# A change to a kernel

A Trainium2 kernel in Tile for eight cores. Each change is traced through the code before it is run; then its result is given, and at the end why.

## The inputs

From the reference program:

~~~python
kernel_name = 'mk_prb_d2_jaxref_r8_9c1601'
~~~

The reference program's inputs, by name, type and shape, before any split over the cores:

~~~text
L0_attn_hidden_states: bfloat16 [2, 1024, 256]
L0_attn_q_w: bfloat16 [256, 256]
L0_attn_q_b: bfloat16 [256]
L0_attn_k_w: bfloat16 [256, 256]
L0_attn_k_b: bfloat16 [256]
L0_attn_v_w: bfloat16 [256, 256]
L0_attn_v_b: bfloat16 [256]
L0_attn_o_w: bfloat16 [256, 256]
L0_attn_o_b: bfloat16 [256]
L0_ffn_W_up: bfloat16 [1024, 256]
L0_ffn_W_gate: bfloat16 [1024, 256]
L0_ffn_W_down: bfloat16 [256, 1024]
L1_attn_q_w: bfloat16 [256, 256]
L1_attn_k_w: bfloat16 [256, 256]
L1_attn_v_w: bfloat16 [256, 256]
L1_attn_q_b: bfloat16 [256]
L1_attn_k_b: bfloat16 [256]
L1_attn_v_b: bfloat16 [256]
L1_attn_out_w: bfloat16 [256, 256]
L1_attn_out_b: bfloat16 [256]
L1_ffn_SU_ug: bfloat16 [256]
L1_ffn_SU_dp: bfloat16 [1024]
L1_ffn_Wscale_ug: bfloat16 [2048]
L1_ffn_Wscale_dp: bfloat16 [256]
L1_ffn_W_up: bfloat16 [1024, 256]
L1_ffn_W_gate: bfloat16 [1024, 256]
L1_ffn_W_down: bfloat16 [256, 1024]
~~~

## The kernel

This version passes the check below. Lines that stand in the diff are not repeated here, as marked.

~~~python
import ml_dtypes
import numpy as np
from concourse import mybir
import concourse.bass as bass
AF = mybir.ActivationFunctionType
OP = mybir.AluOpType
AX = mybir.AxisListType
BF = mybir.dt.bfloat16
F32 = mybir.dt.float32
ALL = ("core_a", "core_b", "hbm")
GROUPS = [list(range(8))]
def input_shard_spec():
    spec = {"L0_attn_hidden_states": ("core_a", ("core_b", "hbm"), None)}
    for n in ("L0_attn_q_w", "L0_attn_k_w", "L0_attn_v_w", "L0_attn_o_w",
              "L1_attn_q_w", "L1_attn_k_w", "L1_attn_v_w", "L1_attn_out_w",
              "L0_ffn_W_up", "L0_ffn_W_gate",
              "L1_ffn_W_up", "L1_ffn_W_gate", "L1_ffn_W_down"):
        spec[n] = (ALL, None)
    spec["L0_ffn_W_down"] = (None, ALL)
    spec["L1_ffn_Wscale_dp"] = (ALL,)
    return spec
def _hadamard(n):
    h = np.ones((1, 1), np.float32)
    while h.shape[0] < n:
        h = np.block([[h, h], [h, -h]])
    return h.astype(np.float32)
def kernel(tc, ins, outs):
    nc = tc.nc
    V, S, G, PE, SP = nc.vector, nc.scalar, nc.gpsimd, nc.tensor, nc.sync
    out = outs[0]
    of = out[:, :, :].flatten_outer_dims()
    p = np.arange(128)
    h128 = _hadamard(128)
    eye = np.eye(128, dtype=np.float32)
    blk = (p[:, None] // 16 == p[None, :] // 16).astype(np.float32)
    cst_a = nc.inline_tensor(np.concatenate([eye, -eye], 1).astype(ml_dtypes.bfloat16), name="cst_a")
    cst_b = nc.inline_tensor(np.concatenate([blk, h128, -h128], 1).astype(ml_dtypes.bfloat16), name="cst_b")
    inv = 1.0 / 10000.0 ** (np.arange(0, 16, 2, dtype=np.float32) / 16)
    ang = np.arange(1024, dtype=np.float32)[None, :] * inv[p % 8][:, None].astype(np.float32)
    sgn = np.where(p % 16 < 8, -1.0, 1.0)[:, None]
    rope = np.zeros((128, 4, 2, 256), np.float32)
    rope[:, :, 0, :] = np.cos(ang).reshape(128, 4, 256)
    rope[:, :, 1, :] = (np.sin(ang) * sgn).reshape(128, 4, 256)
    rope_d = nc.inline_tensor(rope.transpose(1, 0, 2, 3).copy(), name="rope_tab")
    ET = mybir.EngineType
    with tc.sbuf_pool(name="sb", bufs=1) as sb, \
            tc.manual_schedule(engines={ET.PE, ET.Activation, ET.DVE, ET.Pool, ET.SP}):
        def T(shape, dt, name):
            return sb.tile(shape, dt, name=name)
        def mm(o, l, r, first, last=False):
# ... lines 51 to 58 stand in the diff
        cctx = tc.collective(replica_groups=GROUPS, shared_outs=[t[:] for t in gat.values()], sems=len(gat))
        cc = cctx.__enter__()
        gsem = dict(zip(gat, cc.sems))
        def bcast(n, src, pat="R p f -> S p R f"):
            cc.remote_dma_broadcast_einops(gat[n][:], src, remote_sem=gsem[n], repeat=pat)
            cc.wait_inc(gsem[n], 16, acquire=[gat[n][:]])
        u0 = T([128, 3, 256], BF, "u0")
        SP.dma_start(out=u0[:, 0, :], in_=ins["L0_ffn_W_up"][:, :])
        SP.dma_start(out=u0[:, 1, :], in_=ins["L0_ffn_W_gate"][:, :])
        SP.dma_start(out=u0[:, 2, :].rearrange("p (t e) -> p t e", t=2),
                     in_=ins["L0_ffn_W_down"][:, :].rearrange("(t p) e -> p t e", p=128))
        ca = T([128, 256], BF, "ca")
        SP.dma_start(out=ca[:], in_=cst_a[:, :])
        wn0 = T([128, 256], BF, "wn0")
# ... lines 73 to 79 stand in the diff
        rowb = T([128, 8, 256], BF, "rowb")
        V.memset(rowb[:], 0.0)
        rows = {}
        for i, n in enumerate(("L0_attn_k_b", "L0_attn_v_b", "L0_attn_q_b", "L0_attn_o_b", "L1_attn_k_b",
                               "L1_attn_v_b", "L1_attn_q_b", "L1_attn_out_b")):
            rows[n] = rowb[:, i, :]
        def row_dma(n):
            SP.dma_start(out=rows[n][0:1, :], in_=ins[n][:].unsqueeze(0))
        wn1 = T([128, 256], BF, "wn1")
        for i, n in enumerate(("q", "k", "v", "out")):
            SP.dma_start(out=wn1[32 * i:32 * i + 32, :], in_=ins[f"L1_attn_{n}_w"][:, :])
        for n in ("L0_attn_k_b", "L0_attn_v_b", "L0_attn_q_b"):
            row_dma(n)
        pid_g = G.partition_id()
        brA = T([12, 128], BF, "brA")
        wsc = ins["L1_ffn_Wscale_ug"][:].rearrange("(a r p) -> a r p", a=2, r=8)
        G.dma_start(out=brA[0:2, :].unsqueeze(1), in_=wsc[:, bass.ds(pid_g, 1), :])
        u1 = T([128, 2, 256], BF, "u1")
        SP.dma_start(out=cbm[:], in_=cst_b[:, :])
        SP.dma_start(out=brA[2:4, :], in_=ins["L1_ffn_SU_ug"][:].rearrange("(t p) -> t p", t=2))
        SP.dma_start(out=brA[4:12, :], in_=ins["L1_ffn_SU_dp"][:].rearrange("(t p) -> t p", t=8))
        SP.dma_start(out=u1[:, 0, :], in_=ins["L1_ffn_W_up"][:, :])
        SP.dma_start(out=u1[:, 1, :], in_=ins["L1_ffn_W_gate"][:, :])
        for n in ("L0_attn_o_b", "L1_attn_k_b", "L1_attn_q_b", "L1_attn_v_b"):
            row_dma(n)
        pid_sp = SP.partition_id()
        cs = T([128, 2, 256], F32, "cs")
        pos = SP.snap(pid_sp % 4)
        SP.dma_start(out=cs[:].unsqueeze(0).rearrange("a p b c -> p a b c"),
                     in_=rope_d[bass.ds(pos, 1), :, :, :].rearrange("a p b c -> p a b c"))
        d1 = T([32, 1024], BF, "d1")
        SP.dma_start(out=d1[:], in_=ins["L1_ffn_W_down"][:, :])
        dsc = T([32, 1], BF, "dsc")
        SP.dma_start(out=dsc[:], in_=ins["L1_ffn_Wscale_dp"][:].unsqueeze(1))
        row_dma("L1_attn_out_b")
        wrm = T([128, 512], BF, "wrm")
        V.memset(wrm[:], 0.0)
        ones = T([128, 256], BF, "ones")
        V.memset(ones[:], 0.0)
        V.memset(ones[0:1, :], 1.0)
        rsw = T([128, 2, 256], BF, "rsw")
        V.memset(rsw[:], 0.0)
        onesf = T([128, 128], F32, "onesf")
        V.memset(onesf[:], 1.0)
        pwr = T([128, 2], F32, "pwr")
        V.memset(pwr[:], -0.5)
        epsc = T([128, 1], F32, "epsc")
# ... lines 127 to 146 stand in the diff
        ajunk = T([128, 3, 256], BF, "ajunk")
        for i in range(3):
            S.activation(ajunk[:, i, :], u0[:, i, :], AF.Abs, accum_out=asum[:, i:i + 1])
        easum = gat["easum"]
        bcast("easum", asum[:])
        def ln_stats(src, tag):
            mv = T([128, 2, 2], F32, f"mv{tag}")
            ve = T([128, 2], F32, f"ve{tag}")
            rs = T([128, 2], F32, f"rs{tag}")
            for t in range(2):
                st = T([128, 6], F32, f"st{tag}{t}")
                V.bn_stats(out=st[:], in_=src[:, t, :])
                V.bn_aggr(out=mv[:, t, :], in_=st[:])
                V.tensor_scalar(ve[:, t:t + 1], mv[:, t, 1:2], 1e-5, None, OP.add)
                G.tensor_tensor(rs[:, t:t + 1], ve[:, t:t + 1], pwr[:, 0:1], OP.pow)
            return mv, rs
# ... lines 163 to 169 stand in the diff
                    PE.transpose(pt[kt][:, t, :], xn[:, t, 128 * kt:128 * kt + 128], ident)
            S.copy(xt[:, 0, :], fl(pt[0][:]))
# ... lines 172 to 179 stand in the diff
        S.copy(wt0[:], fl(pw0[:]))
        e0 = gat["e0"]
# ... lines 182 to 188 stand in the diff
        V.tensor_reduce(tsum[:], pas[:].rearrange("p (r c) -> p c r", c=3), AX.X, OP.add)
        scl = T([128, 3], F32, "scl")
        V.tensor_scalar(scl[:], tsum[:], 1.0 / 262144.0, 1e-8, OP.mult, OP.add)
        thr = T([128, 2, 3], F32, "thr")
        V.tensor_scalar(thr[:, 0, :], scl[:], 0.5, None, OP.mult)
# ... lines 194 to 217 stand in the diff
        S.copy(wt1[:, :, 0:128], pw1[:])
        wsrc = pw1[:, :, 0:64].rearrange("p k (g a d) -> p k g a d", a=2, d=8)
        wsv = wt1[:, :, 128:192].rearrange("p k (g a d) -> p k g a d", a=2, d=8)
# ... lines 221 to 230 stand in the diff
            mm(pk[t][:], ones[:, 0:128], rows["L0_attn_k_b"], True)
            for kt in range(2):
                mm(pk[t][:], xt0[:, kt, 128 * t:128 * t + 128], e0v[:, kt, 1, :], False, kt == 1)
            S.activation(mk[:, t, :], pk[t][:], AF.Relu, scale=-1.0)
            S.activation(mk[:, t, :], mk[:, t, :], AF.Exp, scale=-1.0)
            V.scalar_tensor_tensor(kp[:, t, :], pk[t][:], 0.0, mk[:, t, :], OP.max, OP.add)
        for t in range(2):
            mm(pv0[:, t, :], ones[:, 0:128], rows["L0_attn_v_b"], t == 0)
# ... lines 239 to 260 stand in the diff
        V.tensor_copy(kvs[:, :, 16:17], pc[:, :, 128:129])
# ... lines 262 to 287 stand in the diff
        kbd = T([128, 2, 136], BF, "kbd")
        maskv = mask.rearrange("p (h e) -> p h e", h=8)
        for m in range(2):
# ... lines 291 to 313 stand in the diff
        wt3 = T([128, 2, 2, 128], BF, "wt3")
        for k2 in range(2):
            S.activation(wt3[:, :, k2, :], ph1[:, :, k2, :], AF.Copy, scale=su_ug[:, k2:k2 + 1])
# ... lines 317 to 359 stand in the diff
        ek = [gat["ek0"], gat["ek1"]]
        ev = gat["ev"]
        def proj(pp, mi, n, m):
            bs = (rows[n], rsw[:, 1 - mi, :])
            for j, mm_ in enumerate((mi, mi + 4)):
                mm(pp[:, j, :], bs[j][:, 128 * m:128 * m + 128], ones[:, :], j == 0)
                for kt in range(2):
                    mm(pp[:, j, :], e1v[:, kt, mm_, 128 * m:128 * m + 128], xt1[:, kt, :], False, kt == 1)
        def ropes(dst, pp, m):
            ra = sb.tile([128, 2, 256], F32, name="ra", tag="ra", bufs=2)
# ... lines 370 to 385 stand in the diff
                mm(pv[:, t, :], xt1[:, kt, 128 * t:128 * t + 128], e1v[:, kt, 2, :], False, kt == 1)
        vn = T([128, 2, 256], BF, "vn")
# ... lines 388 to 396 stand in the diff
        h1 = T([128, 8, 256], BF, "h1")
# ... lines 398 to 406 stand in the diff
            S.activation(fl(th1[:, 2 * h:2 * h + 2, :]), fl(pf[:]), AF.Tanh, scale=0.5)
            pgs.append(pf)
        def ffn1_silu(h):
            V.scalar_tensor_tensor(fl(gt1[:, 2 * h:2 * h + 2, :]), fl(th1[:, 2 * h:2 * h + 2, :]), 1.0, fl(pgs[h][:]), OP.add, OP.mult)
        kb = [T([128, 4, 2, 128], BF, f"kb{m}") for m in range(2)]
        def kcopy(m):
            V.tensor_copy(kb[m][:].rearrange("p r t c -> p r (t c)"), ek[m][:, bass.ds(b4, 4), :])
        def vcopy():
# ... lines 415 to 465 stand in the diff
            V.tensor_copy(wa[:], ph2[:])
            src, dst = wa, wb
            for g in (1, 2, 4):
                sv = src[:].rearrange("p (a b c) -> p a b c", b=2, c=32 * g)
                dv = dst[:].rearrange("p (a b c) -> p a b c", b=2, c=32 * g)
                V.tensor_tensor(dv[:, :, 0, :], sv[:, :, 0, :], sv[:, :, 1, :], OP.add)
                V.tensor_tensor(dv[:, :, 1, :], sv[:, :, 0, :], sv[:, :, 1, :], OP.subtract)
                src, dst = dst, src
            wt4 = T([128, 8, 32], BF, "wt4")
            V.tensor_tensor(wt4[:], src[:].rearrange("p (t c) -> p t c", t=8),
                            su_dp.unsqueeze(2).to_broadcast([128, 8, 32]), OP.mult)
            bcast("e3b", fl(wt4[:]))
        e3b = gat["e3b"]
        e3bv = e3b[:].rearrange("p r (t c) -> p r t c", t=8)
# ... lines 480 to 486 stand in the diff
            f = i - 1
            for t in range(2):
                mm(y1[:, t, :], h1[:, f, 128 * t:128 * t + 128], e3bv[:, :, f, :], False)
# ... lines 490 to 496 stand in the diff
                mm(pq1[0][:, j, :], e1v[:, kt, 4 * j, 128:256], xt1[:, kt, :], False, kt == 1)
            if j == 1:
# ... lines 499 to 566 stand in the diff
~~~

## The check

Each version is built for the chip and then run in the instruction-level simulator with its race detector on. The run must end, and the outputs must be finite and agree with the reference within bounds. A version can fail by a data race, a semaphore race, a deadlock, NaN or inf, wrong values, a read of memory that it has not written, or a refusal by the build. The simulator fills memory that was never written with NaN and refuses most reads of bytes that still belong to an earlier tile. Tile gives a tile its slot at its first write; tiles of one tag take their slots in the order in which the code first writes them, while other ready work may be reordered; a deadlock over slots is found when the kernel is built.

## Change 1, to the kernel above

~~~diff
--- before.py
+++ after.py
@@ -51,8 +51,8 @@
             PE.matmul(o, lhsT=l, rhs=r, start=first, stop=last, skip_group_check=True)
         def fl(ap):
             return ap.rearrange("p a b -> p (a b)")
-        gshape = {"easum": [128, 8, 3], "e0": [128, 8, 8, 32], "e2a": [128, 8, 512], "ekv": [128, 8, 34],
-                  "e2b": [128, 8, 256], "e1": [128, 12, 8, 32], "e3a": [128, 8, 512], "ek0": [128, 8, 256],
+        gshape = {"easum": [128, 8, 3], "e0": [128, 8, 8, 32], "e2u": [128, 8, 256], "e2g": [128, 8, 256],
+                  "ekv": [128, 8, 34], "e2b": [128, 8, 256], "e1": [128, 12, 8, 32], "e3a": [128, 8, 512], "ek0": [128, 8, 256],
                   "ev": [128, 8, 512], "ek1": [128, 8, 256], "e3b": [128, 8, 256], "fin0": [128, 8, 256],
                   "fin1": [128, 8, 256]}
         gat = {n: T(sh, F32 if n in ("easum", "ekv") else BF, n) for n, sh in gshape.items()}
@@ -73,7 +73,7 @@
         x = T([128, 2, 256], BF, "x")
         SP.dma_start(out=x[:], in_=ins["L0_attn_hidden_states"][0, :, :].rearrange("(t p) d -> p t d", p=128))
         for i, n in enumerate(("q", "k", "v", "o")):
-            G.dma_start(out=wn0[32 * i:32 * i + 32, :], in_=ins[f"L0_attn_{n}_w"][:, :])
+            (SP, SP, G, G)[i].dma_start(out=wn0[32 * i:32 * i + 32, :], in_=ins[f"L0_attn_{n}_w"][:, :])
         cbm = T([128, 384], BF, "cbm")
         ident, nident = ca[:, 0:128], ca[:, 128:256]
         mask, had, nhad = cbm[:, 0:128], cbm[:, 128:256], cbm[:, 256:384]
@@ -127,20 +127,18 @@
         V.memset(epsc[:], 1e-6)
         va = T([128, 2, 2, 130], BF, "va")
         V.memset(va[:, :, :, 128:130], 1.0)
-        vb = T([128, 8, 16, 18], BF, "vb")
-        V.memset(vb[:, :, :, 16:18], 1.0)
         pid_v = V.partition_id()
         b4 = V.snap((pid_v // 4) * 4)
         dum = T([128, 1], F32, "dum")
         S.activation(dum[:], epsc[:], AF.Exp)
         psa = tc.psum_pool(name="psa", bufs=1)
         pa = psa.__enter__()
-        def PA(shape, dt, name):
-            return pa.tile(shape, dt, name=name, tag="A", bufs=4)
-        def PB(shape, dt, name):
-            return pa.tile(shape, dt, name=name, tag="B", bufs=4)
+        nps = [0]
+        def PS(bank, shape, dt, name):
+            nps[0] += 1
+            return pa.tile(shape, dt, name=name, tag=f"p{nps[0]}", bufs=1, offset=2048 * bank)
         def warm(n, cols=512):
-            w = PA([128, 512], F32, "w")
+            w = PS(7, [128, 512], F32, "w")
             for _ in range(n):
                 mm(w[:, 0:cols], wrm[:, 0:128], wrm[:, 0:cols], True, True)
         asum = T([128, 3], F32, "asum")
@@ -163,7 +161,7 @@
         def ln_apply(src, mv, rs, tag):
             xn = T([128, 2, 256], BF, f"xn{tag}")
             xt = T([128, 2, 256], BF, f"xt{tag}")
-            pt = [PA([128, 2, 128], BF, f"pt{tag}{kt}") for kt in range(2)]
+            pt = [PS((3, 4)[kt], [128, 2, 128], BF, f"pt{tag}{kt}") for kt in range(2)]
             for t in range(2):
                 V.tensor_scalar(xn[:, t, :], src[:, t, :], mv[:, t, 0:1], rs[:, t:t + 1], OP.subtract, OP.mult)
                 for kt in range(2):
@@ -172,8 +170,7 @@
             V.tensor_copy(xt[:, 1, :], fl(pt[1][:]))
             return xt
         warm(8)
-        y0 = PB([128, 2, 256], F32, "y0")
-        pw0 = PA([128, 2, 128], BF, "pw0")
+        pw0 = PS(0, [128, 2, 128], BF, "pw0")
         for kt in range(2):
             PE.transpose(pw0[:, kt, :], wn0[:, 128 * kt:128 * kt + 128], ident)
         wt0 = T([128, 256], BF, "wt0")
@@ -182,7 +179,7 @@
         bcast("e0", wt0[:].rearrange("p (a c) -> p a c", c=32), "R p a c -> S p a R c")
         e0v = e0[:].rearrange("p (k m) r c -> p k m (r c)", k=2)
         mv0, rs0 = ln_stats(x, "0")
-        pas = PA([128, 24], F32, "pas")
+        pas = PS(1, [128, 24], F32, "pas")
         mm(pas[:], onesf[:], fl(easum[:]), True, True)
         warm(5)
         tsum = T([128, 3], F32, "tsum")
@@ -194,24 +191,25 @@
         V.tensor_scalar(thr[:, 1, :], scl[:], -0.5, None, OP.mult)
         hs0 = thr[:, 0, 0:1]
         tq = T([128, 3, 2, 256], BF, "tq")
-        wt2 = T([128, 768], BF, "wt2")
-        pw2 = [PA([128, 4, 128], F32, "pw2a"), PA([128, 2, 128], F32, "pw2b")]
-        def quant(i):
+        wt2 = T([128, 3, 256], BF, "wt2")
+        def quant(i, bank):
             V.tensor_scalar(tq[:, i, 0, :], u0[:, i, :], thr[:, 0, i:i + 1], None, OP.is_gt)
             V.tensor_scalar(tq[:, i, 1, :], u0[:, i, :], thr[:, 1, i:i + 1], None, OP.is_lt)
+            pw2 = PS(bank, [128, 2, 128], F32, "pw2")
             for h in range(2):
-                o = pw2[i // 2][:, 2 * (i % 2) + h, :]
-                mm(o, tq[:, i, 0, 128 * h:128 * h + 128], ident, i in (0, 2) and h == 0)
-                mm(o, tq[:, i, 1, 128 * h:128 * h + 128], nident, False, True)
-        quant(0)
-        quant(1)
-        S.copy(wt2[:, 0:512], fl(pw2[0][:]))
-        e2a, e2b = gat["e2a"], gat["e2b"]
-        bcast("e2a", wt2[:, 0:512])
-        e2av = e2a[:].rearrange("p r (i k c) -> p r i k c", i=2, k=2)
+                mm(pw2[:, h, :], tq[:, i, 0, 128 * h:128 * h + 128], ident, h == 0)
+                mm(pw2[:, h, :], tq[:, i, 1, 128 * h:128 * h + 128], nident, False, True)
+            S.copy(wt2[:, i, :], fl(pw2[:]))
+            bcast(("e2u", "e2g", "e2b")[i], wt2[:, i, :])
+        quant(0, 2)
         xt0 = ln_apply(x, mv0, rs0, "0")
-        warm(4)
-        pw1 = PA([128, 2, 128], BF, "pw1")
+        quant(1, 5)
+        e2 = [gat["e2u"][:].rearrange("p r (k c) -> p r k c", k=2), gat["e2g"][:].rearrange("p r (k c) -> p r k c", k=2)]
+        e2b = gat["e2b"]
+        vb = T([128, 8, 16, 32], BF, "vb")
+        V.memset(vb[:, :, :, 16:32], 0.0)
+        V.memset(vb[:, :, :, 16:17], 1.0)
+        pw1 = PS(0, [128, 2, 128], BF, "pw1")
         for kt in range(2):
             PE.transpose(pw1[:, kt, :], wn1[:, 128 * kt:128 * kt + 128], ident)
         wt1 = T([128, 2, 192], BF, "wt1")
@@ -221,10 +219,28 @@
         for a in range(2):
             S.copy(wsv[:, :, :, a, :], wsrc[:, :, :, 1 - a, :])
         e1 = gat["e1"]
-        bcast("e1", wt1[:].rearrange("p a (m c) -> p (a m) c", c=32), "R p a c -> S p a R c")
         e1v = e1[:].rearrange("p (k m) r c -> p k m (r c)", k=2)
-        pk = [PA([128, 256], F32, f"pk{t}") for t in range(2)]
-        pv0 = PB([128, 2, 256], F32, "pv0")
+        warm(2)
+        h0 = T([128, 8, 256], BF, "h0")
+        th = T([128, 4, 512], BF, "th")
+        ta = T([128, 4, 512], BF, "ta")
+        gg = T([128, 4, 512], BF, "gg")
+        def ffn0_mm(i, fp, bank):
+            pf = PS(bank, [128, 2, 256], F32, "pf")
+            for f in range(2):
+                for kt in range(2):
+                    mm(pf[:, f, :], e2[i][:, 2 * fp + f, kt, :], xt0[:, kt, :], kt == 0 and f == 0, kt == 1)
+            return pf
+        def ffn0_up(fp, bank):
+            pf = ffn0_mm(0, fp, bank)
+            S.activation(th[:, fp, :], fl(pf[:]), AF.Tanh, scale=hs0)
+            V.scalar_tensor_tensor(ta[:, fp, :], th[:, fp, :], 1.0, fl(pf[:]), OP.add, OP.mult)
+        def ffn0_gate(fp, bank, eng):
+            pf = ffn0_mm(1, fp, bank)
+            S.activation(gg[:, fp, :], fl(pf[:]), AF.Copy, scale=cprod[:])
+            eng.tensor_tensor(fl(h0[:, 2 * fp:2 * fp + 2, :]), ta[:, fp, :], gg[:, fp, :], OP.mult)
+        pk = [PS((1, 5)[t], [128, 256], F32, f"pk{t}") for t in range(2)]
+        pv0 = PS(3, [128, 2, 256], F32, "pv0")
         mk = T([128, 2, 256], F32, "mk")
         kp = T([128, 2, 256], BF, "kp")
         for t in range(2):
@@ -239,22 +255,11 @@
             for kt in range(2):
                 mm(pv0[:, t, :], xt0[:, kt, 128 * t:128 * t + 128], e0v[:, kt, 2, :], False, kt == 1)
         S.copy(va[:, :, :, 0:128], pv0[:].rearrange("p t (m c) -> p t m c", m=2))
-        pq = PB([128, 2, 256], F32, "pq")
-        for m in range(2):
-            mm(pq[:, m, :], rows["L0_attn_q_b"][:, 128 * m:128 * m + 128], ones[:, :], m == 0)
-            for kt in range(2):
-                mm(pq[:, m, :], e0v[:, kt, 0, 128 * m:128 * m + 128], xt0[:, kt, :], False, kt == 1)
-        quant(2)
-        S.copy(wt2[:, 512:768], fl(pw2[1][:]))
-        mq = T([128, 2, 256], F32, "mq")
-        qp = T([128, 2, 256], BF, "qp")
-        S.activation(mq[:], pq[:], AF.Relu, scale=-1.0)
-        S.activation(mq[:], mq[:], AF.Exp, scale=-1.0)
-        pc = PB([128, 2, 130], F32, "pc")
+        ffn0_up(0, 2)
+        pc = PS(1, [128, 2, 130], F32, "pc")
         for t in range(2):
             for m in range(2):
                 mm(pc[:, m, :], kp[:, t, 128 * m:128 * m + 128], va[:, t, m, :], m == 0 and t == 0, t == 1)
-        warm(6)
         kvm = T([128, 2, 128], F32, "kvm")
         V.tensor_tensor(kvm[:], pc[:, :, 0:128], mask.unsqueeze(1).to_broadcast([128, 2, 128]), OP.mult)
         kvs = T([128, 2, 17], F32, "kvs")
@@ -262,26 +267,23 @@
         V.tensor_reduce(kvs[:, :, 0:16], kvm[:].rearrange("p m (h e) -> p m e h", h=8), AX.X, OP.add)
         ekv = gat["ekv"]
         bcast("ekv", fl(kvs[:]))
-        V.scalar_tensor_tensor(fl(qp[:]), fl(pq[:]), 0.0, fl(mq[:]), OP.max, OP.add)
-        bcast("e2b", wt2[:, 512:768])
+        ffn0_up(1, 0)
         cprod = T([128, 1], F32, "cprod")
         V.tensor_scalar(cprod[:], scl[:, 0:1], scl[:, 1:2], scl[:, 2:3], OP.mult, OP.mult)
         V.tensor_scalar(cprod[:], cprod[:], 0.5, None, OP.mult)
-        h0 = T([128, 8, 256], BF, "h0")
-        def ffn0(fp):
-            pf = [PA([128, 2, 256], F32, f"pf{i}") for i in range(2)]
-            for i in range(2):
-                for f in range(2):
-                    for kt in range(2):
-                        mm(pf[i][:, f, :], e2av[:, 2 * fp + f, i, kt, :], xt0[:, kt, :], kt == 0 and f == 0, kt == 1)
-            th = sb.tile([128, 512], BF, name="th", tag="th", bufs=2)
-            gg = sb.tile([128, 512], BF, name="gg", tag="gg", bufs=2)
-            ta = sb.tile([128, 512], BF, name="ta", tag="ta", bufs=2)
-            S.activation(th[:], fl(pf[0][:]), AF.Tanh, scale=hs0)
-            S.activation(gg[:], fl(pf[1][:]), AF.Copy, scale=cprod[:])
-            V.scalar_tensor_tensor(ta[:], th[:], 1.0, fl(pf[0][:]), OP.add, OP.mult)
-            V.tensor_tensor(fl(h0[:, 2 * fp:2 * fp + 2, :]), ta[:], gg[:], OP.mult)
-        ffn0(0)
+        pq = PS(4, [128, 2, 256], F32, "pq")
+        for m in range(2):
+            mm(pq[:, m, :], rows["L0_attn_q_b"][:, 128 * m:128 * m + 128], ones[:, :], m == 0)
+            for kt in range(2):
+                mm(pq[:, m, :], e0v[:, kt, 0, 128 * m:128 * m + 128], xt0[:, kt, :], False, kt == 1)
+        mq = T([128, 2, 256], F32, "mq")
+        qp = T([128, 2, 256], BF, "qp")
+        S.activation(mq[:], pq[:], AF.Relu, scale=-1.0)
+        S.activation(mq[:], mq[:], AF.Exp, scale=-1.0)
+        V.scalar_tensor_tensor(fl(qp[:]), fl(pq[:]), 0.0, fl(mq[:]), OP.max, OP.add)
+        ffn0_up(2, 5)
+        quant(2, 7)
+        bcast("e1", wt1[:].rearrange("p a (m c) -> p (a m) c", c=32), "R p a c -> S p a R c")
         kvt = T([128, 34], F32, "kvt")
         V.tensor_reduce(kvt[:], ekv[:, bass.ds(b4, 4), :].rearrange("p r f -> p f r"), AX.X, OP.add)
         kvtv = kvt[:].rearrange("p (m f) -> p m f", m=2)
@@ -291,23 +293,71 @@
             V.tensor_scalar(kbd[:, m, 128:136], maskv[:, :, 0], kvtv[:, m, 16:17], None, OP.mult)
             V.tensor_tensor(kbd[:, m, 0:128].rearrange("p (h e) -> p h e", h=8), maskv,
                             kvtv[:, m, 0:16].unsqueeze(1).to_broadcast([128, 8, 16]), OP.mult)
-        pcb = PA([128, 12], BF, "pcb")
+        ffn0_gate(0, 2, G)
+        ffn0_up(3, 3)
+        an = T([128, 2, 256], BF, "an")
+        rz0 = T([128, 2, 2, 8], F32, "rz0")
+        pn = []
+        for t in range(2):
+            pn.append(PS((1, 4)[t], [128, 2, 136], F32, f"pn{t}"))
+            for m in range(2):
+                mm(pn[t][:, m, :], qp[:, m, 128 * t:128 * t + 128], kbd[:, m, :], m == 0, True)
+        ffn0_gate(1, 0, G)
+        for t in range(2):
+            V.tensor_scalar(rz0[:, t, :, :], pn[t][:, :, 128:136], 1e-6, None, OP.add)
+        for t in range(2):
+            V.reciprocal(rz0[:, t, :, :], rz0[:, t, :, :])
+        for t in range(2):
+            for m in range(2):
+                V.tensor_tensor(an[:, t, 128 * m:128 * m + 128].rearrange("p (h e) -> p h e", h=8),
+                                pn[t][:, m, 0:128].rearrange("p (h e) -> p h e", h=8),
+                                rz0[:, t, m, :].unsqueeze(2).to_broadcast([128, 8, 16]), OP.mult)
+        ffn0_gate(2, 2, V)
+        y0 = PS(6, [128, 2, 256], F32, "y0")
+        for t in range(2):
+            mm(y0[:, t, :], ones[:, 0:128], rows["L0_attn_o_b"], t == 0)
+            mm(y0[:, t, :], ident, x[:, t, :], False)
+        pat = PS(1, [128, 2, 256], BF, "pat")
+        for t in range(2):
+            for m in range(2):
+                PE.transpose(pat[:, m, 128 * t:128 * t + 128], an[:, t, 128 * m:128 * m + 128], ident)
+        ffn0_gate(3, 5, V)
+        at0 = T([128, 2, 256], BF, "at0")
+        S.copy(at0[:], pat[:])
+        for f in range(4):
+            for t in range(2):
+                mm(y0[:, t, :], h0[:, f, 128 * t:128 * t + 128], e2b[:, f, :], False)
+        for t in range(2):
+            for m in range(2):
+                mm(y0[:, t, :], at0[:, m, 128 * t:128 * t + 128], e0v[:, m, 3, :], False)
+        for f in range(4, 8):
+            for t in range(2):
+                mm(y0[:, t, :], h0[:, f, 128 * t:128 * t + 128], e2b[:, f, :], False, f == 7)
+        pcb = PS(7, [128, 12], BF, "pcb")
         PE.transpose(pcb[:], brA[:], ident[0:12, 0:12])
         cb = T([128, 12], F32, "cb")
         S.copy(cb[:], pcb[:])
         su_ug, su_dp = cb[:, 2:4], cb[:, 4:12]
         du = T([128, 2, 128], BF, "du")
         for i in range(2):
-            V.tensor_scalar(du[:, i, :], ident, cb[:, i:i + 1], (1.0 / 32.0, 1.0 / 16.0)[i], OP.mult, OP.mult)
-        pu1 = PA([128, 4, 128], F32, "pu1")
+            G.tensor_scalar(du[:, i, :], ident, cb[:, i:i + 1], (1.0 / 32.0, 1.0 / 16.0)[i], OP.mult, OP.mult)
+        for i, n in enumerate(("L1_attn_k_b", "L1_attn_q_b")):
+            for a in range(2):
+                G.tensor_copy(rsw[0:1, i, :].rearrange("p (g a d) -> p g a d", a=2, d=8)[:, :, a, :],
+                              rows[n][0:1, :].rearrange("p (g a d) -> p g a d", a=2, d=8)[:, :, 1 - a, :])
+        par = T([128, 2], F32, "par")
+        pm = mask.rearrange("p (a b) -> p a b", b=32)
+        mv1, rs1 = ln_stats(y0, "1")
+        for e in range(2):
+            V.tensor_reduce(par[:, e:e + 1], pm[:, :, 16 * e:16 * e + 1].rearrange("p a b -> p (a b)"), AX.X, OP.max)
+        pu1 = PS(0, [128, 4, 128], F32, "pu1")
         for i in range(2):
             for kt in range(2):
                 mm(pu1[:, 2 * i + kt, :], u1[:, i, 128 * kt:128 * kt + 128], du[:, i, :], i == 0 and kt == 0, True)
         ut = T([128, 4, 128], BF, "ut")
         S.copy(ut[:], pu1[:])
         utv = ut[:].rearrange("p (i k) c -> p i k c", i=2)
-        ffn0(1)
-        ph1 = PB([128, 2, 2, 128], F32, "ph1")
+        ph1 = PS(2, [128, 2, 2, 128], F32, "ph1")
         for k2 in range(2):
             for kt in range(2):
                 mm(ph1[:, :, k2, :], nhad if (k2 == 1 and kt == 1) else had, utv[:, :, kt, :], k2 == 0 and kt == 0, kt == 1)
@@ -317,43 +367,8 @@
         e3a = gat["e3a"]
         e3av = e3a[:].rearrange("p r (i k c) -> p r i k c", i=2, k=2)
         bcast("e3a", wt3[:].rearrange("p a b c -> p (a b c)"))
-        an = T([128, 2, 256], BF, "an")
-        rz0 = T([128, 2, 2, 8], F32, "rz0")
-        pn = []
-        for t in range(2):
-            pn.append(PB([128, 2, 136], F32, f"pn{t}"))
-            for m in range(2):
-                mm(pn[t][:, m, :], qp[:, m, 128 * t:128 * t + 128], kbd[:, m, :], m == 0, True)
-        for t in range(2):
-            V.tensor_scalar(rz0[:, t, :, :], pn[t][:, :, 128:136], 1e-6, None, OP.add)
-            V.reciprocal(rz0[:, t, :, :], rz0[:, t, :, :])
-        for t in range(2):
-            for m in range(2):
-                V.tensor_tensor(an[:, t, 128 * m:128 * m + 128].rearrange("p (h e) -> p h e", h=8),
-                                pn[t][:, m, 0:128].rearrange("p (h e) -> p h e", h=8),
-                                rz0[:, t, m, :].unsqueeze(2).to_broadcast([128, 8, 16]), OP.mult)
-        ffn0(2)
-        pat = PB([128, 2, 256], BF, "pat")
-        for t in range(2):
-            for m in range(2):
-                PE.transpose(pat[:, m, 128 * t:128 * t + 128], an[:, t, 128 * m:128 * m + 128], ident)
-        at0 = T([128, 2, 256], BF, "at0")
-        S.copy(at0[:], pat[:])
-        ffn0(3)
-        for t in range(2):
-            mm(y0[:, t, :], ones[:, 0:128], rows["L0_attn_o_b"], t == 0)
-            mm(y0[:, t, :], ident, x[:, t, :], False)
-            for m in range(2):
-                mm(y0[:, t, :], at0[:, m, 128 * t:128 * t + 128], e0v[:, m, 3, :], False)
-        for i, n in enumerate(("L1_attn_k_b", "L1_attn_q_b")):
-            for a in range(2):
-                G.tensor_copy(rsw[0:1, i, :].rearrange("p (g a d) -> p g a d", a=2, d=8)[:, :, a, :],
-                              rows[n][0:1, :].rearrange("p (g a d) -> p g a d", a=2, d=8)[:, :, 1 - a, :])
-        for f in range(8):
-            for t in range(2):
-                mm(y0[:, t, :], h0[:, f, 128 * t:128 * t + 128], e2b[:, f, :], False, f == 7)
-        warm(10)
-        mv1, rs1 = ln_stats(y0, "1")
+        x1 = T([128, 2, 256], F32, "x1")
+        warm(4)
         xt1 = ln_apply(y0, mv1, rs1, "1")
         kT = T([128, 2, 256], BF, "kT")
         qT = T([128, 2, 256], BF, "qT")
@@ -370,16 +385,15 @@
             V.tensor_tensor(ra[:], pp[:], cs[:], OP.mult)
             V.tensor_tensor(dst[:, m, :], ra[:, 0, :], ra[:, 1, :], OP.add)
         qm = T([128, 2, 2, 2, 128], BF, "qm")
-        par = T([128, 2], F32, "par")
-        pm = mask.rearrange("p (a b) -> p a b", b=32)
         def qmask(m):
             for e in range(2):
                 V.tensor_scalar(qm[:, m, :, e, :], qT[:, m, :].rearrange("p (t c) -> p t c", t=2), par[:, e:e + 1], None, OP.mult)
-        pk0 = PA([128, 2, 256], F32, "pk0")
+        S.copy(x1[:], y0[:])
+        pk0 = PS(0, [128, 2, 256], F32, "pk0")
         proj(pk0, 1, "L1_attn_k_b", 0)
         ropes(kT, pk0, 0)
         bcast("ek0", kT[:, 0, :])
-        pv = PB([128, 2, 256], F32, "pv")
+        pv = PS(1, [128, 2, 256], F32, "pv")
         for t in range(2):
             mm(pv[:, t, :], ones[:, 0:128], rows["L1_attn_v_b"], t == 0)
             for kt in range(2):
@@ -388,9 +402,7 @@
         S.copy(vn[:], pv[:])
         ev = gat["ev"]
         bcast("ev", fl(vn[:]))
-        for e in range(2):
-            V.tensor_reduce(par[:, e:e + 1], pm[:, :, 16 * e:16 * e + 1].rearrange("p a b -> p (a b)"), AX.X, OP.max)
-        pq0 = PA([128, 2, 256], F32, "pq0")
+        pq0 = PS(2, [128, 2, 256], F32, "pq0")
         proj(pq0, 0, "L1_attn_q_b", 0)
         ropes(qT, pq0, 0)
         qmask(0)
@@ -398,9 +410,8 @@
         th1 = T([128, 8, 256], BF, "th1")
         gt1 = T([128, 8, 256], BF, "gt1")
         pgs = []
-        x1 = T([128, 2, 256], F32, "x1")
-        def ffn1_gate(h, pool):
-            pf = pool([128, 2, 256], F32, "pg")
+        def ffn1_gate(h, bank):
+            pf = PS(bank, [128, 2, 256], F32, "pg")
             for f in range(2):
                 for kt in range(2):
                     mm(pf[:, f, :], e3av[:, 2 * h + f, 1, kt, :], xt1[:, kt, :], kt == 0 and f == 0, kt == 1)
@@ -415,51 +426,39 @@
             for t in range(2):
                 V.tensor_copy(vb[:].rearrange("p (r t) h c -> p r t h c", t=2)[:, :, t, :, 0:16],
                               ev[:, bass.ds(b4, 4), 256 * t:256 * t + 256].rearrange("p r (h c) -> p r h c", h=16))
-        ffn1_gate(0, PA)
-        ffn1_gate(1, PA)
+        ffn1_gate(0, 3)
+        ffn1_gate(1, 6)
         ffn1_silu(0)
         kcopy(0)
         ffn1_silu(1)
-        pk1 = PB([128, 2, 256], F32, "pk1")
+        pk1 = PS(4, [128, 2, 256], F32, "pk1")
         proj(pk1, 1, "L1_attn_k_b", 1)
-        ffn1_gate(2, PB)
-        ffn1_gate(3, PB)
-        V.tensor_copy(x1[:], y0[:])
+        ffn1_gate(2, 5)
+        ffn1_gate(3, 7)
         ropes(kT, pk1, 1)
         bcast("ek1", kT[:, 1, :])
-        ffn1_silu(2)
-        ffn1_silu(3)
-        vcopy()
-        psa.__exit__(None, None, None)
-        psb = tc.psum_pool(name="psb", bufs=1)
-        ps = psb.__enter__()
-        def PS_S(shape, dt, name):
-            return ps.tile(shape, dt, name=name, tag="S", bufs=2)
-        def PS_O(shape, dt, name):
-            return ps.tile(shape, dt, name=name, tag="O", bufs=2)
-        def PS_M(shape, dt, name):
-            return ps.tile(shape, dt, name=name, tag="M", bufs=1)
         y1 = None
         pus = [None] * 4
         def ffn1_up(f):
             h = f // 2
             if f % 2 == 0:
-                pus[h] = PS_M([128, 2, 256], F32, "pu")
+                pus[h] = PS(7, [128, 2, 256], F32, "pu")
             for kt in range(2):
                 mm(pus[h][:, f % 2, :], e3av[:, f, 0, kt, :], xt1[:, kt, :], kt == 0 and f % 2 == 0, kt == 1)
             if f % 2 == 1:
                 V.tensor_tensor(h1[:, 2 * h:2 * h + 2, :], gt1[:, 2 * h:2 * h + 2, :], pus[h][:], OP.mult)
+        dt_ = T([128, 256], BF, "dt_")
         def down_weights():
             dscf = T([32, 1], F32, "dscf")
             V.tensor_scalar(dscf[:], dsc[:], 1.0 / 32.0, None, OP.mult)
             d1s = T([32, 1024], BF, "d1s")
             V.tensor_scalar(d1s[:], d1[:], dscf[:], None, OP.mult)
-            pd1 = PS_M([128, 8, 32], BF, "pd1")
+            pd1 = PS(7, [128, 8, 32], BF, "pd1")
             for t in range(8):
                 PE.transpose(pd1[:, t, :], d1s[:, 128 * t:128 * t + 128], ident[0:32, 0:32])
-            dt_ = T([128, 256], BF, "dt_")
             V.tensor_copy(dt_[:], fl(pd1[:]))
-            ph2 = PS_M([128, 256], F32, "ph2")
+        def down_hadamard():
+            ph2 = PS(7, [128, 256], F32, "ph2")
             mm(ph2[:], had, dt_[:], True, True)
             wa = T([128, 256], F32, "wa")
             wb = T([128, 256], F32, "wb")
@@ -480,7 +479,7 @@
         def ffn1_down(i):
             nonlocal y1
             if i == 0:
-                y1 = ps.tile([128, 2, 256], F32, name="y1", tag="Y", bufs=1)
+                y1 = PS(6, [128, 2, 256], F32, "y1")
                 for t in range(2):
                     mm(y1[:, t, :], ones[:, 0:128], rows["L1_attn_out_b"], t == 0)
                 return
@@ -490,7 +489,7 @@
         pq1 = [None]
         def q1(j):
             if j == 0:
-                pq1[0] = PS_M([128, 2, 256], F32, "pq1")
+                pq1[0] = PS(7, [128, 2, 256], F32, "pq1")
             bs = (rows["L1_attn_q_b"], rsw[:, 1, :])
             mm(pq1[0][:, j, :], bs[j][:, 128:256], ones[:, :], j == 0)
             for kt in range(2):
@@ -499,68 +498,88 @@
                 ropes(qT, pq1[0], 1)
                 qmask(1)
                 kcopy(1)
-        side = {1: lambda: q1(0), 2: lambda: q1(1)}
-        for f in range(8):
-            side[4 + f] = lambda f=f: ffn1_up(f)
-        side[12] = down_weights
-        for i in range(9):
-            side[20 + i] = lambda i=i: ffn1_down(i)
         fin = [gat["fin0"], gat["fin1"]]
-        def scores(qt, m, jp, kp2):
-            s = PS_S([128, 2, 2, 256], F32, "s")
+        chunks = [(qt, m, jp, kp2) for qt in range(2) for m in range(2) for jp in range(2) for kp2 in range(4)]
+        prs = [None] * 32
+        po = {}
+        def scores(ci):
+            qt, m, jp, kp2 = chunks[ci]
+            s = PS(2 * (ci % 2), [128, 2, 2, 256], F32, "s")
             for kt in range(2):
                 for j in range(2):
                     r0 = 32 * (2 * jp + j)
                     mm(s[:, j, kt, :], kb[m][r0:r0 + 32, kp2, kt, :],
                        qm[r0:r0 + 32, m, qt, :, :].rearrange("p a b -> p (a b)"), kt == 0, True)
-            pr = sb.tile([128, 2, 2, 2, 128], BF, name="pr", tag="pr", bufs=6)
-            S.activation(pr[:].rearrange("p a b c d -> p (a b c d)"),
+            prs[ci] = sb.tile([128, 2, 2, 2, 128], BF, name="pr", tag="pr", bufs=7)
+            S.activation(prs[ci][:].rearrange("p a b c d -> p (a b c d)"),
                          s[:].rearrange("p a b c -> p (a b c)"), AF.Exp, scale=0.25)
-            return pr
-        def values(po, pr, m, jp, kp2, first):
-            for j in range(2):
-                for e in range(2):
-                    hd = 8 * m + 2 * (2 * jp + j) + e
-                    for kt in range(2):
-                        mm(po[:, hd, :], pr[:, j, kt, e, :], vb[:, 2 * kp2 + kt, hd, 0:17], first, kp2 == 3 and kt == 1)
-                        first = False
-        def finish(qt, po):
-            rz = T([128, 16], F32, f"rz{qt}")
-            V.reciprocal(rz[:], po[:, :, 16])
-            on = T([128, 16, 16], BF, f"on{qt}")
-            V.tensor_tensor(on[:], po[:, :, 0:16], rz[:].unsqueeze(2).to_broadcast([128, 16, 16]), OP.mult)
-            pot = PS_M([128, 2, 128], BF, f"pot")
-            onf = fl(on[:])
-            for m in range(2):
-                PE.transpose(pot[:, m, :], onf[:, 128 * m:128 * m + 128], ident)
-            ot = T([128, 2, 128], BF, f"ot{qt}")
-            V.tensor_copy(ot[:], pot[:])
-            for m in range(2):
-                mm(y1[:, qt, :], ot[:, m, :], e1v[:, m, 3, :], False, m == 1)
+        def values(ci):
+            qt, m, jp, kp2 = chunks[ci]
+            if jp == 0 and kp2 == 0:
+                po[qt, m] = PS(4 + m, [128, 2, 128], F32, "po")
+            for kt in range(2):
+                for j in range(2):
+                    for e in range(2):
+                        c = 2 * j + e
+                        mm(po[qt, m][32 * c:32 * c + 32, jp, :], vb[:, 2 * kp2 + kt, 8 * m + 4 * jp + c, :],
+                           prs[ci][:, j, kt, e, :], jp == 0 and kp2 == 0 and kt == 0, kp2 == 3 and kt == 1)
+        ost = {}
+        def norm_a(qt, m):
+            o = T([128, 2, 128], BF, f"oT{qt}{m}")
+            (S.copy if qt == 1 and m == 1 else V.tensor_copy)(o[:], po[qt, m][:])
+            ost[qt, m] = o
+        def norm_b(qt, m):
+            pt = PS(4 + m, [128, 2, 4, 32], BF, "pto")
+            for g in range(2):
+                PE.transpose(pt[:, g, :, :].rearrange("p a b -> p (a b)"), ost[qt, m][:, g, :], ident)
+            rz = T([128, 2, 4], F32, f"rz{qt}{m}")
+            V.reciprocal(rz[:], pt[:, :, :, 16])
+            on = T([128, 2, 4, 16], BF, f"on{qt}{m}")
+            V.tensor_tensor(on[:], pt[:, :, :, 0:16], rz[:].unsqueeze(3).to_broadcast([128, 2, 4, 16]), OP.mult)
+            ost[qt, m] = on
+        def norm_c(qt, m):
+            pt = PS(4 + m, [128, 128], BF, "ptc")
+            PE.transpose(pt[:], ost[qt, m][:].rearrange("p a b c -> p (a b c)"), ident)
+            ot = T([128, 128], BF, f"ot{qt}{m}")
+            V.tensor_copy(ot[:], pt[:])
+            ost[qt, m] = ot
+        def norm_d(qt, m):
+            mm(y1[:, qt, :], ost[qt, m][:], e1v[:, m, 3, :], False, m == 1)
+        def store(qt):
             res = T([128, 256], BF, f"res{qt}")
             V.tensor_tensor(res[:], y1[:, qt, :], x1[:, qt, :], OP.add)
             bcast(f"fin{qt}", res[:])
             SP.dma_start(out=of.rearrange("(r t p) d -> t p r d", t=2, p=128)[qt], in_=fin[qt][:])
-        chunks = [(qt, m, jp, kp2) for qt in range(2) for m in range(2) for jp in range(2) for kp2 in range(4)]
-        pos_ = [None, None]
-        prs = []
-        LAG = 3
-        def late(i):
-            qt, m, jp, kp2 = chunks[i]
-            first = pos_[qt] is None
-            if first:
-                pos_[qt] = PS_O([128, 16, 17], F32, "po")
-            values(pos_[qt], prs[i], m, jp, kp2, first)
-        for ci, c in enumerate(chunks):
-            prs.append(scores(*c))
+        side = {i: [] for i in range(32)}
+        side[1].append(lambda: ffn1_silu(2))
+        side[2].append(lambda: ffn1_silu(3))
+        side[3].append(lambda: q1(0))
+        side[4].append(lambda: q1(1))
+        for f in range(8):
+            side[5 + f].append(lambda f=f: ffn1_up(f))
+        side[14].append(down_weights)
+        side[15].append(down_hadamard)
+        for i in range(9):
+            side[18 + i].append(lambda i=i: ffn1_down(i))
+        LAG = 4
+        for k, (qt, m) in enumerate(((0, 0), (0, 1), (1, 0))):
+            c0 = 8 * k + 7 + LAG
+            for d, fn in ((0, norm_a), (1, norm_b), (2, norm_c)):
+                side[c0 + d].append(lambda fn=fn, qt=qt, m=m: fn(qt, m))
+        side[27] += [lambda: norm_d(0, 0), lambda: norm_d(0, 1), lambda: store(0)]
+        side[29].append(lambda: norm_d(1, 0))
+        for ci in range(32):
+            scores(ci)
+            if ci == 3:
+                vcopy()
             if ci >= LAG:
-                late(ci - LAG)
-            if ci in side:
-                side[ci]()
-            if ci == 28:
-                finish(0, pos_[0])
-        for i in range(LAG):
-            late(32 - LAG + i)
-        finish(1, pos_[1])
-        psb.__exit__(None, None, None)
+                values(ci - LAG)
+            for fn in side[ci]:
+                fn()
+        for ci in range(32 - LAG, 32):
+            values(ci)
+        for fn in (norm_a, norm_b, norm_c, norm_d):
+            fn(1, 1)
+        store(1)
+        psa.__exit__(None, None, None)
         cctx.__exit__(None, None, None)
~~~

### Trace

1. Hunks in order.
- `gshape`: `e2a` becomes `e2u` and `e2g`, `[128, 8, 256]` each. `gat` goes from 13 to 14 entries, and so does `sems`.
- `wn0`: the q and k loads move to SP; v and o stay on G.
- `vb` moves and widens to `[128, 8, 16, 32]`. PSUM tags A and B give way to `PS(bank, ...)`, one tag per tile at `offset=2048 * bank`.
- `ln_apply`, `pw0`, `pas`, `quant` and `pw1` get fixed banks. `quant` now copies and broadcasts each matrix.
- ffn0 splits into `ffn0_up` and `ffn0_gate`, two gates multiplying on G. `pq`, `pn`, `pat`, `y0`, `pcb`, `du`, `rsw` and `par` are reordered. `e1` is broadcast later.
- Layer 1 gets fixed banks, and `x1` is copied by S. The second PSUM pool goes.
- Attention values come out transposed in 32-partition strips. `norm_a` to `norm_d` and `store` replace `finish`. LAG is 4 and `pr` bufs is 7.

2. Renamed broadcast. `bcast(("e2u", "e2g", "e2b")[i], wt2[:, i, :])` sends 256 columns, and each destination is `[128, 8, 256]`. Column order is (h, 128). `e2` reads it as `(k c)` with k=2, the order `e2av` had within i. `e2b[:, f, :]` still gets the third matrix. Each name has its own `gsem[n]`, used once with `wait_inc(..., 16)`, so no semaphore is shared between transfers. Sizes and names agree.

3. `wn0`. Four writes cover partitions 0-31, 32-63, 64-95 and 96-127, on two issuing engines. They are disjoint. The transpose into `pw0` reads the whole tile, so it depends on all four.

4. Do two live tiles share a bank in layer 0? Uses per bank, in code order:
- 0: `pw0`, `pw1`, up(1), gate(1), `pu1`.
- 1: `pas`, `pk0`, `pc`, `pn0`, `pat`.
- 2: `pw2`(0), up(0), gate(0), gate(2), `ph1`.
- 3: `pt0`, `pv0`, up(3), then layer 1's `pt1` of kt 0.
- 4: `pt` of kt 1, `pq`, `pn1`, then layer 1's `pt` of kt 1.
- 5: `pw2`(1), `pk1`, up(2), gate(3).
- 6: `y0`.
- 7: warm tiles, `pw2`(2), `pcb`, warm.
Each last read is written before the next tile's first write. For example, `kvs` and `kvm` read `pc` before `pn0`, and the `an` products read `pn[0]` before `pat`. `qp` reads `pq` before `pn1`. No overlap found.

5. Layer 1 up to the scores. `pk0` is in 0, `pv` in 1, `pq0` in 2 and gate(0) in 3. Gate(1) is in 6, `pk1` in 4, gate(2) in 5 and gate(3) in 7. Bank 6 held `y0`; its last read is `S.copy(x1[:], y0[:])`, printed before `ffn1_gate(1, 6)`. `ffn1_silu(0)` and `(1)` free 3 and 6 before the scores.

6. Scores. `s` is 2·2·256·4 = 4096 bytes, two banks. Even ci takes banks 0-1 and odd ci takes 2-3. At ci=0 and 1 the old holders have been read by `ropes`, `S.copy(vn...)` and silu(0). At ci=2 the write must wait for activation 0, which needs only the scores of ci=0. Row groups j=0 and j=1 write different banks, which the PSUM rule on row tiles requires.

7. Bank 7 in the loop. silu(3) runs at ci=2, `q1(0)` opens the bank at 3, and `ropes` reads it at 4. `ffn1_up` pairs occupy 5-6, 7-8, 9-10 and 11-12, each closed by its product. `pd1` is at 14 and `ph2` at 15. `dt_`, now outside, is written at 14 and read at 15. Bank 6 gets `y1` at 18.

8. Banks 4 and 5. `po[0,0]` is opened by values(0) at ci=4 and ended by values(7) at 11. `side[11]` runs after it, so `norm_a` sees the finished sum. `pto` comes at 12 and `ptc` at 13. `po[1,0]` opens at 20 in bank 4. `po[0,1]` opens at 12 in bank 5, silu(2) having run at 1, and ends at 19, with norms at 19-21. `po[1,0]` ends at 27, with norms at 27-29. `po[1,1]` opens at 28 in bank 5. All are disjoint in time. `side[29]` holds `norm_c(1,0)` before `norm_d(1,0)`, because the norm loop appends first.

9. Does one strip's start clear another's sum? Output is `po[qt, m][32 * c:32 * c + 32, jp, :]`, with start at `jp == 0 and kp2 == 0 and kt == 0`. Four starts come in one bank, c=0..3, each on its own 32 partitions. By the Trainium skill on PSUM, the start clears the bank only in the quadrants written, so c=1 leaves c=0 alone. For jp=1 no start is given; those columns' bits are clear, so the first write overwrites. The next seven add. Chunk order completes kp2 0..3 of jp 0, then jp 1. The sums are right.

10. Is that operand legal? `vb[:, 2 * kp2 + kt, 8 * m + 4 * jp + c, :]` is `[128, 32]`, so M=32. Output starts are 0, 32, 64 or 96, the allowed column-tile starts. The moving operand is `[128, 128]`. All use the full row span, so no two row tiles race; different column tiles may share a bank.

11. Who writes `vb` 16:32? `V.memset(..., 16:32, 0.0)` then `16:17` to 1.0. `vcopy` at ci=3 fills 0:16, and values(0) is at ci=4. Hence all 128 partitions of `po` are finite, row 16 of each strip being the denominator.

12. Head order. hd = 8m+4jp+2j+e equals the old 8m+2(2jp+j)+e. The transpose gives `[q, g, c, 32]`. Index 16 is inverted and 0:16 multiplied. Flattening (g c d) gives 128 columns in head order, matching `e1v[:, m, 3, :]`. Rounding the unnormalised sum and denominator to bf16 adds some tenths of a percent, which is small beside the residual but is a cost in accuracy.

13. `y1`. The start is only on t=0's bias; t=1 finds clear bits. `norm_d(0,1)` ends row 0 at ci=27, after `ffn1_down(8)` at 26. `store(0)` reads `y1[:, 0, :]`, and PE writes `y1[:, 1, :]` at 29 in the same bank. This would collide if unordered, but both go through one tile, whose same-bank accesses by two engines are serialised.

14. Slots of `pr`. At ci the live ones are ci-4 to ci, five of seven. No wait on a future value arises.

15. G operands. `eng.tensor_tensor` takes `ta`, `gg` and `h0`; `du` takes `ident` and `cb`. All are in SBUF, so GpSimd's ban on PSUM is kept. `cprod` is assigned before the first `ffn0_gate`. `th`, `ta` and `gg` have four separate slices, so gates running late find their own data.

16. Cycle between engines? Each broadcast needs only earlier work (`wt1` is ready long before `e1` is sent), and `e1v` is first read in `proj`. Every PE wait points at earlier V, S, G or SP code. No backward edge is seen.

17. New SBUF is about 3.5 KiB for `vb`, 6 for `th`/`ta`/`gg`, 2 for `pr` and some 4 for the norm tiles. The `gat` buffers come to about 60 KiB, and the other printed tiles do not bring the sum near 208 KiB.

18. Weighing. No fault was found in the lifetimes, the start flags or the operand rules. The riskiest access is the strip-wise accumulation into one bank, closed by `jp == 0 and kp2 == 0 and kt == 0` per quadrant. What remains is how the builder treats overlapping explicit offsets, and the bf16 denominator. The forecast is a pass.

Verdict before the run: it passes the check (chance of passing: 79 in 100).

### Result

The version passed the check.

## Why change 1 passed

A near version deadlocked:

~~~text
concourse.bass_interp.DeadlockException: Deadlock detected!
Tile pq1_621 (needed by I-622, InstMatmult from kernel.py::51) is waiting for a slot of tag 'p45' of pool 'psa' (bufs=1); live tiles on the bytes of that tag's free slots: pg_595.
If tiles on the same bytes must be live at the same time, give one of them other bytes, for example with offset= or a larger ring window.
Core 0, ins I-623, InstMatmult from kernel.py::51 deadlocked waiting for instruction I-622, InstMatmult from kernel.py::51 to start in instruction I-623
Core 0, ins I-624, InstMatmult from kernel.py::51 deadlocked waiting for instruction I-623, InstMatmult from kernel.py::51 to start in instruction I-624
[cut]
~~~

From that version to this one:

~~~diff
--- before.py
+++ after.py
@@ -552,10 +552,12 @@
             SP.dma_start(out=of.rearrange("(r t p) d -> t p r d", t=2, p=128)[qt], in_=fin[qt][:])
         side = {i: [] for i in range(32)}
-        side[1] += [lambda: q1(0), lambda: ffn1_silu(2)]
-        side[2] += [lambda: q1(1), lambda: ffn1_silu(3)]
+        side[1].append(lambda: ffn1_silu(2))
+        side[2].append(lambda: ffn1_silu(3))
+        side[3].append(lambda: q1(0))
+        side[4].append(lambda: q1(1))
         for f in range(8):
-            side[4 + f].append(lambda f=f: ffn1_up(f))
-        side[13].append(down_weights)
-        side[14].append(down_hadamard)
+            side[5 + f].append(lambda f=f: ffn1_up(f))
+        side[14].append(down_weights)
+        side[15].append(down_hadamard)
         for i in range(9):
             side[18 + i].append(lambda i=i: ffn1_down(i))
~~~

The easiest place to break was bank 7. Under `manual_schedule` with `PS(bank, ...)`, every tile on that bank takes the same 2048 bytes with one slot, so a new tile can be written only once the old tile's last read is done, and that read must not stand in its engine's order behind work that needs the new tile.

`ffn1_gate(3, 7)` leaves `pg` in bank 7, and `ffn1_silu(3)` reads it through `pgs[h]`. `q1(0)` then opens `pq1` in the same bank. The passing version puts `ffn1_silu(3)` in `side[2]` and `q1(0)` in `side[3]`, so the read comes first.

The near version has `side[1] += [lambda: q1(0), lambda: ffn1_silu(2)]` and `ffn1_silu(3)` only in `side[2]`, behind `q1(1)`, whose `ropes` reads `pq1` on V, the engine of `ffn1_silu(3)`. The first matmul of `pq1` needs bytes that `pg` still holds for a later reader. The message says this: `pq1_621` waits for a slot of tag `'p45'` while `pg_595` is live. That this `pg` is the h=3 one follows from its bank: the tiles of `ffn1_gate(0, 3)`, `(1, 6)` and `(2, 5)` lie on other bytes. The rule comes from the message and the code's order.

The moves to `side[5 + f]`, `side[14]` and `side[15]` shift `ffn1_up` and the down tiles one chunk later. They still come after `q1(1)`, whose `ropes` is the last read of `pq1`.

On a chip. No chip run of this version is shown, and a pass in the simulator leaves that open.

The trace in hindsight. The forecast was right. Step 7 decided it: "silu(3) runs at ci=2, `q1(0)` opens the bank at 3" is exactly the order that the near version lacked.

Step 17's first three figures hold as growth: 8·16·(32−18)·2 = 3584 bytes for `vb`, 6 KiB for `th`/`ta`/`gg` (from 6 to 3·4·512·2 bytes = 12 KiB), and one more `pr` buffer of 2 KiB. Its "some 4" is the whole size of the norm tiles, 4224 bytes; they replace 2176 bytes of `finish`, so the growth there is 2 KiB. Its `gat` figure of "about 60 KiB" holds: the buffers come to 60,576 bytes, 59.2 KiB.

Steps 13 and 16 rested on how Tile orders accesses and waits; the pass settles both for the simulator. It also settles step 18's doubts about explicit offsets and the bf16 denominator.

To carry over. When tag-based PSUM slots become fixed banks under a manual schedule, list each bank's tiles in code order and check that the last read of one is issued before the first write of the next, including reads deferred into side lists.
